# Expert-token transposes in the FFN moved from the tensor engine to 16-bit-plane DMA transposes, with routing scratch regrouped into one shared region

A Trainium2 kernel in raw Bass, reviewed for correctness before it was run.

## The reference

~~~python
import numpy as np
import jax
import jax.numpy as jnp
def _softmax(x, axis=-1):
    return jax.nn.softmax(x, axis=axis)
def _gelu(x):
    return jax.nn.gelu(x, approximate=True)
def _silu(x):
    return jax.nn.silu(x)
def _sigmoid(x):
    return jax.nn.sigmoid(x)
def _layernorm(x, axis=-1, eps=1e-05):
    m = jnp.mean(x, axis=axis, keepdims=True)
    v = jnp.var(x, axis=axis, keepdims=True)
    return (x - m) / jnp.sqrt(v + eps)
def _scatter_add(tgt, idx, src, axis=0):
    return tgt.at[idx].add(src)
def _segment_sum(src, seg, n):
    return jax.ops.segment_sum(src, seg, n)
kernel_name = 'mk_macaron_d1_jaxref_r4_24a286'
def setup_inputs(seed: int=0):
    np.random.seed(seed)
    _w = jnp.asarray
    def _L0_attn_setup():
        import jax, jax.numpy as jnp
        import numpy as np
        import math
        B, T, D, H = (4, 512, 256, 16)
        HD = D // H
        ROPE_BASE = 10000.0
        def apply_rope(x):
            t, hd = (x.shape[2], x.shape[3])
            half = hd // 2
            theta = 1.0 / ROPE_BASE ** (jnp.arange(0, hd, 2, dtype=jnp.float32) / hd)
            pos = jnp.arange(1, t + 1, dtype=jnp.float32)
            ang = pos[:, None] * theta[None, :]
            ang = jnp.concatenate([ang, ang], axis=-1)
            sin, cos = (jnp.sin(ang), jnp.cos(ang))
            rot = jnp.concatenate([-x[..., half:], x[..., :half]], axis=-1)
            return x * cos[None, None, :, :] + rot * sin[None, None, :, :]
        key = jax.random.key(seed)
        ks = jax.random.split(key, 9)
        s = 1.0 / math.sqrt(D)
        return {'x': jax.random.normal(ks[0], (B, T, D), dtype=jnp.float32), 'Wq': jax.random.normal(ks[1], (D, D), dtype=jnp.float32) * s, 'bq': jax.random.normal(ks[2], (D,), dtype=jnp.float32) * 0.01, 'Wk': jax.random.normal(ks[3], (D, D), dtype=jnp.float32) * s, 'bk': jax.random.normal(ks[4], (D,), dtype=jnp.float32) * 0.01, 'Wv': jax.random.normal(ks[5], (D, D), dtype=jnp.float32) * s, 'bv': jax.random.normal(ks[6], (D,), dtype=jnp.float32) * 0.01, 'Wo': jax.random.normal(ks[7], (D, D), dtype=jnp.float32) * s, 'bo': jax.random.normal(ks[8], (D,), dtype=jnp.float32) * 0.01}
    _L0_attn_in = _L0_attn_setup()
    def _L0_ffn_setup():
        import jax, jax.numpy as jnp
        import numpy as np
        B, S, D = (4, 1024, 256)
        E, F_EXP = (16, 512)
        F_C = 2.0
        F_SH = 512
        key = jax.random.key(seed)
        ks = jax.random.split(key, 8)
        s = 0.02
        return {'hidden_states': jax.random.normal(ks[0], (B, S, D), jnp.float32), 'gate_w': jax.random.normal(ks[1], (E, D), jnp.float32) * s, 'Wg': jax.random.normal(ks[2], (E, F_EXP, D), jnp.float32) * s, 'Wu': jax.random.normal(ks[3], (E, F_EXP, D), jnp.float32) * s, 'Wd': jax.random.normal(ks[4], (E, D, F_EXP), jnp.float32) * s, 'Ws_g': jax.random.normal(ks[5], (F_SH, D), jnp.float32) * s, 'Ws_u': jax.random.normal(ks[6], (F_SH, D), jnp.float32) * s, 'Ws_d': jax.random.normal(ks[7], (D, F_SH), jnp.float32) * s}
    _L0_ffn_in = _L0_ffn_setup()
    _d = {'L0_attn_x': _L0_attn_in['x'], 'L0_attn_Wq': _L0_attn_in['Wq'], 'L0_attn_bq': _L0_attn_in['bq'], 'L0_attn_Wk': _L0_attn_in['Wk'], 'L0_attn_bk': _L0_attn_in['bk'], 'L0_attn_Wv': _L0_attn_in['Wv'], 'L0_attn_bv': _L0_attn_in['bv'], 'L0_attn_Wo': _L0_attn_in['Wo'], 'L0_attn_bo': _L0_attn_in['bo'], 'L0_ffn_gate_w': _L0_ffn_in['gate_w'], 'L0_ffn_Wg': _L0_ffn_in['Wg'], 'L0_ffn_Wu': _L0_ffn_in['Wu'], 'L0_ffn_Wd': _L0_ffn_in['Wd'], 'L0_ffn_Ws_g': _L0_ffn_in['Ws_g'], 'L0_ffn_Ws_u': _L0_ffn_in['Ws_u'], 'L0_ffn_Ws_d': _L0_ffn_in['Ws_d']}
    _x0 = _d['L0_attn_x']
    _d['L0_attn_x'] = jax.random.normal(jax.random.fold_in(jax.random.key(seed), 1), (2, 2048, 256), dtype=_x0.dtype)
    del _x0
    return _d
def reference(L0_attn_x, L0_attn_Wq, L0_attn_bq, L0_attn_Wk, L0_attn_bk, L0_attn_Wv, L0_attn_bv, L0_attn_Wo, L0_attn_bo, L0_ffn_gate_w, L0_ffn_Wg, L0_ffn_Wu, L0_ffn_Wd, L0_ffn_Ws_g, L0_ffn_Ws_u, L0_ffn_Ws_d):
    def _L0_attn_ref(x, Wq, bq, Wk, bk, Wv, bv, Wo, bo):
        import jax, jax.numpy as jnp
        import numpy as np
        import math
        B, T, D, H = (4, 512, 256, 16)
        HD = D // H
        ROPE_BASE = 10000.0
        def apply_rope(x):
            t, hd = (x.shape[2], x.shape[3])
            half = hd // 2
            theta = 1.0 / ROPE_BASE ** (jnp.arange(0, hd, 2, dtype=jnp.float32) / hd)
            pos = jnp.arange(1, t + 1, dtype=jnp.float32)
            ang = pos[:, None] * theta[None, :]
            ang = jnp.concatenate([ang, ang], axis=-1)
            sin, cos = (jnp.sin(ang), jnp.cos(ang))
            rot = jnp.concatenate([-x[..., half:], x[..., :half]], axis=-1)
            return x * cos[None, None, :, :] + rot * sin[None, None, :, :]
        b, t, d = x.shape
        h, hd = (H, HD)
        q = x @ Wq.T + bq
        k = x @ Wk.T + bk
        v = x @ Wv.T + bv
        split = lambda z: z.reshape(b, t, h, hd).transpose(0, 2, 1, 3)
        q, k, v = (split(q), split(k), split(v))
        q = apply_rope(q)
        k = apply_rope(k)
        scale = math.sqrt(hd)
        att = jnp.einsum('bhqd,bhkd->bhqk', q, k) / scale
        mask = jnp.tril(jnp.ones((t, t), dtype=bool))
        att = jnp.where(mask[None, None, :, :], att, -jnp.inf)
        att = jax.nn.softmax(att, axis=-1)
        y = jnp.einsum('bhqk,bhkd->bhqd', att, v)
        y = y.transpose(0, 2, 1, 3).reshape(b, t, d)
        y = y @ Wo.T + bo
        return y
    def _L0_ffn_ref(hidden_states, gate_w, Wg, Wu, Wd, Ws_g, Ws_u, Ws_d):
        import jax, jax.numpy as jnp
        import numpy as np
        B, S, D = (4, 1024, 256)
        E, F_EXP = (16, 512)
        F_C = 2.0
        F_SH = 512
        b, s, d = hidden_states.shape
        e = gate_w.shape[0]
        cap = int(s * F_C / e)
        logits = jnp.einsum('bsd,ed->bse', hidden_states, gate_w)
        scores = jax.nn.softmax(logits, axis=-1).transpose(0, 2, 1)
        topk_w, topk_idx = jax.lax.top_k(scores, cap)
        x_tok = jnp.take_along_axis(hidden_states[:, None, :, :], topk_idx[..., None], axis=2)
        g = jnp.einsum('becd,efd->becf', x_tok, Wg)
        u = jnp.einsum('becd,efd->becf', x_tok, Wu)
        h = jax.nn.gelu(g, approximate=False) * u
        eo = jnp.einsum('becf,edf->becd', h, Wd) * topk_w[..., None]
        offs = (jnp.arange(b) * s)[:, None, None]
        flat_idx = (topk_idx + offs).reshape(-1)
        flat = jnp.zeros((b * s, d), hidden_states.dtype)
        flat = flat.at[flat_idx].add(eo.reshape(-1, d))
        out = flat.reshape(b, s, d)
        gs = jnp.einsum('bsd,fd->bsf', hidden_states, Ws_g)
        us = jnp.einsum('bsd,fd->bsf', hidden_states, Ws_u)
        shared = jnp.einsum('bsf,df->bsd', jax.nn.gelu(gs, approximate=False) * us, Ws_d)
        return out + shared
    x = L0_attn_x
    x = x + 0.5 * _L0_ffn_ref(_layernorm(x, axis=-1), L0_ffn_gate_w, L0_ffn_Wg, L0_ffn_Wu, L0_ffn_Wd, L0_ffn_Ws_g, L0_ffn_Ws_u, L0_ffn_Ws_d)
    x = x + _L0_attn_ref(_layernorm(x, axis=-1), L0_attn_Wq, L0_attn_bq, L0_attn_Wk, L0_attn_bk, L0_attn_Wv, L0_attn_bv, L0_attn_Wo, L0_attn_bo)
    x = x + 0.5 * _L0_ffn_ref(_layernorm(x, axis=-1), L0_ffn_gate_w, L0_ffn_Wg, L0_ffn_Wu, L0_ffn_Wd, L0_ffn_Ws_g, L0_ffn_Ws_u, L0_ffn_Ws_d)
    return x
_drawn_inputs = setup_inputs
def setup_inputs(seed=0):
    import zlib
    import numpy as np
    out = dict(_drawn_inputs(seed))
    spreads = {}
    factors = {'L0_attn_bq': 58.644,
     'L0_attn_bk': 64.0,
     'L0_attn_bv': 5.7,
     'L0_attn_bo': 16.242,
     'L0_ffn_gate_w': 8.0,
     'L0_ffn_Wg': 8.0,
     'L0_ffn_Wu': 8.0,
     'L0_ffn_Wd': 8.0,
     'L0_ffn_Ws_g': 4.386,
     'L0_ffn_Ws_u': 5.078,
     'L0_ffn_Ws_d': 4.747}
    for name, (base, spread) in spreads.items():
        noise = np.random.default_rng([zlib.crc32(name.encode()), seed]).standard_normal(out[name].shape)
        drawn = base * np.exp(spread * noise) if base else spread * noise
        out[name] = jnp.asarray(drawn.astype(out[name].dtype))
    for name, factor in factors.items():
        out[name] = (out[name] * factor).astype(out[name].dtype)
    return out
~~~

## The kernel before

This version passed the check below.

Parts that the change does not touch are left out, as marked.

~~~python
import itertools
from contextlib import ExitStack
import numpy as np
B, S, D = 2, 2048, 256
N = B * S
P = 128
NT = N // P
TPB = S // P
NQ = NT // 4
E, F = 16, 512
CAP = S * 2 // E
H, HD = 16, 16
VW = HD + 1
DC = D // P
FC = F // P
ROW = D + E
WQ = 16
EPS = 1e-5
SAFE_NORMS = 14000.0
XQ_AT = 100 * 1024
EARLY = 2
WARM = 16
EO_AT, TRIG_AT = 164 * 1024, 132 * 1024 + 32
LEAD_AT = 16 * 1024
QKV_AT = 216 * 1024
COLUMNS_AT = (32 * 1024, 64 * 1024)
TURNED_EARLY = 3
RAW_AT = 150 * 1024
AHEAD, READY, APART = 4, 7, 6
LOADS = 30
BIASED = 62
TURNED = 16
NBITS = 30
ROWS_RING = 4
# ... lines 35 to 38 left out
class Signal:
    def __init__(self, sem, by):
        self.sem, self.by, self.base, self.total = sem, by, 0, 0
    def part(self, ins, amount):
        ins.then_inc(self.sem, amount)
        self.total += amount
# ... lines 45 to 106 left out
class Planner:
    EXP, EXP_ENDS, SCORED, VALUED, FREED = 0.905, 1.03, 0.21, 0.1, 0.08
    DRAIN, KEYS, SCORES, ROWS, VALUES, PIECE = 0.114, 0.12, 0.213, 0.026, 0.427, 0.78
    COPY, ADD, MASK, MASK_IN, MASK_OUT = 3.0, 1.5, 0.65, 0.1, 0.8
    WAITING, LATE, WIDTH, RUN = 0.6, 2.0, 100, 3
# ... lines 112 to 225 left out
        piece_at = {st[1]: p for st, p in zip(put, self.pieces)}
        split_at = {st[2]: p[:2] for st, p in zip(put, self.pieces) if st[2] is not None}
        return slot, split_at, piece_at, {p: st[3] for st, p in zip(put, self.pieces)}
class Program:
    def __init__(self, nc, ins, out):
        import concourse.bass as bass
        from concourse import mybir
        self.nc, self.bass, self.ins, self.out = nc, bass, ins, out
        self.f32, self.f32r = mybir.dt.float32, mybir.dt.float32r
        self.bf16, self.f16, self.i32 = mybir.dt.bfloat16, mybir.dt.float16, mybir.dt.int32
        self.ACT, self.ALU, self.AX = mybir.ActivationFunctionType, mybir.AluOpType, mybir.AxisListType
        def dram(name, shape):
            return nc.dram_tensor(name, shape, self.f32, kind="Internal").ap()
        self.x1 = dram("x_after_ffn1", [N, D])
        self.x2 = dram("x_after_attn", [N, D])
        self.table = dram("token_table", [N, ROW])
        self.qk = [dram(n, [B * H * 2 * HD, S]) for n in ("q_rows", "k_rows")]
        self.shift = dram("shift", [B * H, 2, S])
    def counter(self, name, by=1):
        if name not in self.signals:
            self.signals[name] = Signal(self.own.sem(name), by)
        return self.signals[name]
    def region(self, st, name, size):
        at = self.nc.sbuf_base + -self.nc.sbuf_base % 32
        st.sb(name, [P, size // 4])
# ... lines 251 to 255 left out
    def scope(self):
# ... lines 257 to 259 left out
        st.sb = lambda name, shape, dt=self.f32: st.enter_context(nc.sbuf_tensor(tag + name, shape, dt))
        st.ps = lambda name, shape, dt=self.f32: st.enter_context(nc.psum_tensor(tag + name, shape, dt))
        st.sem = lambda name: st.enter_context(nc.semaphore(tag + name))
# ... lines 263 to 266 left out
    def load_stack(self, eng, dst, a, b, head, sem):
        tab, ds = self.head_rows(a, b), self.bass.ds
        for lo, n in ((0, 2 * HD), (2 * HD, HD)) if a == 0 else ((0, HD), (HD, 2 * HD)):
            eng.dma_start(dst[lo:lo + n, :].bitcast(self.f32), tab[0:n, ds(head - b * H, 1), :]).then_inc(sem, 16)
    def product3(self, pe, out, w_hi, w_lo, x_hi, x_lo, start, stop):
        pe.matmul(out, w_hi, x_hi, start=start, stop=False)
        pe.matmul(out, w_hi, x_lo, start=False, stop=False)
        return pe.matmul(out, w_lo, x_hi, start=False, stop=stop)
    def load_constants(self, st):
# ... lines 276 to 281 left out
        G = P // WQ
# ... lines 283 to 340 left out
    def make_constants(self, g):
# ... lines 342 to 345 left out
        g.tensor_tensor(self.gate[:, :, at + E:at + 2 * E], self.raw_gate[:, :, :], self.gate[:, :, at:at + E].bitcast(self.f32),
                        ALU.subtract).then_inc(self.s_const, 1)
    def make_masks(self, g):
        g.wait_ge(self.s_masks, 48)
# ... lines 350 to 356 left out
    def ffn(self, x, out, first=0, ready=0, lead=False):
        nc, ALU, ACT, AX, bass = self.nc, self.ALU, self.ACT, self.AX, self.bass
        f32, f32r, bf16 = self.f32, self.f32r, self.bf16
        J, NI, W = NQ, NQ + E, 4 * P
        KN = 6
        with self.scope() as t:
            KB = 1024
# ... lines 364 to 367 left out
            raw = [t.sb("raw_g", [P, DC, F]), t.sb("raw_u", [P, DC, F])]
            assert nc.sbuf_base == base + COLUMNS_AT[0] and COLUMNS_AT[1] == COLUMNS_AT[0] + 32 * KB
            columns_at = [region(f"columns{h}", 32 * KB) for h in range(2)]
            raw.append(t.sb("raw_d", [P, FC, D]))
            assert nc.sbuf_base == base + XQ_AT
            hidden_at = region("hidden", 32 * KB)
            weights_at.append(region("weights1", 24 * KB))
            XT = [self.columns[h][:, :, :, :] for h in range(2)]
            wts = [weights_at[k]("wts", [P, 6, DC * F], f32r) for k in range(2)]
            if lead:
                wts += [columns_at[h]("wts", [P, 6, DC * F], f32r, 8 * KB) for h in range(2)]
            xn_all = weights_at[0]("xn", [P, KN, 4, D], f32)
            hT = [hidden_at(f"hT{h}", [P, 2, FC, W], f32r, 16 * KB * h) for h in range(2)]
            xq_all = hidden_at("xq", [P, J, 4, D], f32)
            gl, hf = t.sb("gl", [P, 2, W]), t.sb("hf", [P, 2, W])
            assert nc.sbuf_base == base + EO_AT
            region("eo", 8 * KB)
            eo = self.eo
            xr = t.sb("xr", [P, 2, 4, ROW])
            wt = t.sb("wt", [P, 2, 4])
            scores = t.sb("scores", [P, 4, B, 4, E])
            rows = t.sb("rows", [P, 4, P])
            idx = t.sb("idx", [P, E, B, CAP // P], self.i32)
            st6, mv = t.sb("st6", [P, 2, 4, 6]), t.sb("mv", [P, 2, 4, 2])
            std, rstd, shift = (t.sb(n_, [P, 2, 4]) for n_ in ("std", "rstd", "shift"))
            mx = t.sb("mx", [P, NT])
            cand, either, drop = (t.sb(n_, [P, 1], self.i32) for n_ in ("cand", "either", "drop"))
            warm = t.sb("warm", [1, 1])
            ge, cnt = t.sb("ge", [P, 4 * P], bf16), t.sb("cnt", [P, 1], self.f16)
            pGU = t.ps("pGU", [P, 4, W])
            pD = t.ps("pD", [P, 2, 2, D])
            pX, pC = t.ps("pX", [P, W]), t.ps("pC", [P, W])
            spare = xr[:, :, :, :].rearrange("p k q w -> p k (q w)")
            mean = pC[:, 0:2 * 4 * 2].rearrange("p (k j w) -> p k j w", k=2, j=4) if lead else mv
            lg, dif, ex = (spare[:, k, o:o + NT * E].rearrange("p (t e) -> p t e", e=E)
# ... lines 403 to 445 left out
            s_so = [sig(f"shared_out{k}", 16) for k in range(2)]
            s_rows = [sig(f"gathered{k}", 64) for k in range(2)]
            s_sc = [sig(f"scattered{k}", 64) for k in range(2)]
            s_lg, s_lgT = sig("pe_lg"), sig("act_lgT")
            s_LT, s_L, s_turned, s_T, s_G, s_U, s_D, s_tot, s_rpe = (sig("pe_" + n_) for n_ in
                ("LT", "L", "rows", "T", "G", "U", "D", "tot", "route"))
            s_std, s_xn, s_xh, s_ex, s_gelu, s_hh, s_wh = (sig("act_" + n_) for n_ in
                ("std", "xn", "xh", "ex", "gelu", "hh", "wh"))
            s_st6, s_mv, s_rstd, s_shift, s_xl, s_soft, s_rowed, s_mul, s_hl, s_ev, s_wl, s_wt, s_dif, s_cnt, s_v, s_go, s_hot, s_idx = (
                sig("dve_" + n_) for n_ in ("stats", "mv", "rstd", "shift", "xl", "soft", "rows", "mul", "hl", "ev", "wl", "wt",
                                            "dif", "cnt", "route", "go", "hot", "idx"))
            s_wls, s_whs = sig("pool_wl"), sig("pool_wh")
            lowered = lambda n: 2 * n - (4 if ready else 0)
            left = lambda q: q - 2 if ready and q < 5 else q - 1
            s_Dq, s_evq = sig("pe_last_D"), sig("dve_last_ev")
            last_banks = (pD[:, 0, 0, :], pX[:, 0:D], pD[:, 1, 0, :], pC[:, 0:D])
            own_bank = lambda q: last_banks[q if lead else (1, 3, 0, 2)[q]]
            hooks = [(1, h) for h in "cfg"] + [(s, h) for s in range(2, J + 1) for h in "abcdefg"]
            search = {at: n for n, at in enumerate(hooks[:NBITS])}
            TE = TPB * E
            G = P // WQ
            NG = E // G
            FAR, ROUND = 4096.0, float(3 << 22)
            diag = t.sb("diag", [P, B * E])
            thr, need = t.sb("thr", [P, B, E]), t.sb("need", [P, B, E])
            gt, eq, sel = (t.sb(n_, [P, B, TPB, E], bf16) for n_ in ("gt", "eq", "sel"))
            TG = 4
            NTG = TPB // TG
            in_group = t.sb("in_group", [P, B, NTG, E], bf16)
            hi, lo = t.sb("hi", [P, B * TE], bf16), t.sb("lo", [P, B * TE], bf16)
            own = t.sb("own", [P, B, NG, WQ, G])
            found = t.sb("found", [P, B, NG, 2, G])
            best = t.sb("best", [P, 1], self.i32)
            rank, quot = spare[:, 0, 0:B * TE], spare[:, 0, B * TE:2 * B * TE]
            fits = spare[:, 1, 0:B * TE].rearrange("p (b t e) -> p b t e", b=B, e=E)
            mine = spare[:, 1, B * TE:2 * B * TE].rearrange("p (c w g) -> p c w g", w=8, g=G)
            hot_hi = columns_at[0]("hot_hi", [P, TPB * NG, WQ, G], self.f16)
            hot_lo = columns_at[0]("hot_lo", [P, WQ, TE], self.f16, 8 * KB)
            tok = columns_at[1]("tok", [P, WQ, TE], self.f16)
            flat = lambda a_: a_[:, :, :, :].rearrange("p b t e -> p (b t e)")
            by_expert = pC[:, 0:B * E].rearrange("p (b e) -> p b e", e=E)
# ... lines 487 to 528 left out
            def digits(v):
# ... lines 530 to 532 left out
                link(v, v.scalar_tensor_tensor(lo[:, :], quot, -float(WQ), rank, ALU.mult, ALU.add))
            def one_hot(v, hot, part, b):
                for w_ in range(WQ):
                    src = part[:, b * TE:(b + 1) * TE]
# ... lines 537 to 598 left out
            R = J - 2
# ... lines 600 to 614 left out
            def split_lo(eng, k, w, by):
                by.done(eng.tensor_tensor(weight(k, w, 1), raw[w][:, :, :], weight(k, w, 0).bitcast(f32), ALU.subtract))
            def on_sync(sp):
                def load_x(q):
                    s_x[q].done(sp.dma_start(xq(q), xv[q]))
                def load_weight(e, w):
                    s_wl.wait(sp, 3 * (e - 1) + w + 1)
                    s_raw[w].done(sp.dma_start(raw[w][:, :, :], expert_src[w][e]))
                def load_residual(d):
                    s_so[d % 2].wait(sp, d // 2)
                    s_res[d % 2].done(sp.dma_start(eo[:, d % 2, :, :], xv[d]))
                for q in range(J):
                    if q >= first and not ready:
                        load_x(q)
                    if lead and q == 4:
                        self.load_masks(sp)
                for w in range(3):
                    s_raw[w].done(sp.dma_start(raw[w][:, :, :], shared_src[w]))
                if ready:
                    self.store_last(sp)
                    for k in range(4):
# ... lines 636 to 648 left out
                load_residual(3)
                load_residual(4)
                load_residual(5)
                load_weight(1, 0)
                load_residual(6)
                load_residual(7)
                load_weight(1, 1)
                load_weight(1, 2)
                for e in range(2, E):
                    for w in range(3):
                        load_weight(e, w)
                if lead:
                    self.load_projection_weights(sp)
                    s_wl.wait(sp, 3 * E)
                    for k in range(2):
                        s_so[k].wait(sp, J // 2 + 1)
                    for q in range(2):
                        self.counter(f"proj_x_lead{q}", 16).done(sp.dma_start(self.lead_x[q][:, :, :], ov[q]))
                    s_D.wait(sp, 2 * (NI - 1))
                    for k in range(S // W):
                        part = slice(k * W, (k + 1) * W)
                        self.counter("proj_trig" if k else "proj_trig_first", 16).done(sp.dma_start(self.trig[:, :, part], self.ins["c_rope"][:, :, part]))
                else:
                    for k in range(2):
                        s_sc[k].wait(sp, E // 2 - (1 - k) / 2)
                        s_so[k].wait(sp, J // 2 + 1)
            def on_tensor(t_):
                def turn_x(q):
# ... lines 677 to 680 left out
                    else:
                        t_.wait_ge(*self.s_norm.at(q + 1))
                    s_xh.wait(t_, 2 * left(q))
                    if ready and left(q) <= 2:
                        t_.wait_ge(*self.lowered[left(q) - 1])
                    else:
                        s_xl.wait(t_, lowered(left(q)))
                    for j in range(4):
                        for c in range(DC):
                            m = t_.transpose(pT(q, c)[:, j * P:(j + 1) * P], row(q, j, slice(c * P, (c + 1) * P)), self.ident[:, :])
                    s_LT.done(m)
                def logits(q):
                    if ready and q < 2:
                        t_.wait_ge(*self.lowered[q])
                    else:
                        t_.wait_ge(*s_xl.at(lowered(q + 1)))
                    b, r = q // 4, q % 4
                    if ready and r == 0:
# ... lines 699 to 719 left out
                def gu(s, f, hook={}, h=None):
                    i = s - 1
                    n, k, col = number(s, f, h), slot(i), column(i)
                    if f == 0:
                        s_xl.wait(t_, lowered(max(i + 1, J)))
                        if i < J:
                            t_.wait_ge(*s_wls.at(2))
# ... lines 727 to 798 left out
                    s_ev.wait(t_, 2 * d)
                    t_.wait_ge(*s_hl.at(4 * d + 2 * FC - 1))
                    last_row(d, 2, range(FC - 1))
                    t_.wait_ge(*s_hl.at(4 * d + 2 * FC))
                    last_row(d, 2, range(FC - 1, FC))
                    last_row(d, 3, range(FC))
                def turn(item, c):
                    if c == 0:
                        s_rows[item % 2].wait(t_, (item - J) // 2 + 1)
                    if item > J:
                        s_xl.wait(t_, lowered(item - 1) + c + 1)
                    for q in range(4):
                        m = t_.transpose(turned(c)[:, q * P:(q + 1) * P], xr[:, item % 2, q, c * P:(c + 1) * P], self.ident[:, :])
                    s_T.done(m)
                if lead:
                    t_.wait_ge(self.s_ident, 16)
                for q in range(J + 2):
                    if (TURNED_EARLY if ready else 0) <= q < J:
                        turn_x(q)
                    if q >= 2:
# ... lines 819 to 839 left out
                down(J + 1, 0)
                turn(J, 0)
                turn(J, 1)
                down(J + 1, 1)
                for s in range(J + 1, NI + (2 if lead else 0)):
                    if s <= NI:
                        gu(s, 0)
                        if lead and s == NI:
                            down(s, 0)
                            down(s, 1)
                        gu(s, 1)
                    if s < NI:
                        turn(s, 0)
                        turn(s, 1)
                    if s > NI:
                        last_down(NI - 1)
                    elif s > J + 1 and not (lead and s == NI):
                        down(s, 0)
                        down(s, 1)
                    if s <= NI:
                        gu(s, 2)
                        gu(s, 3)
                if not lead:
# ... lines 863 to 867 left out
            def on_scalar(a):
# ... lines 869 to 880 left out
                        s_LT.wait(a, q - KN + 1)
                    for j in range(4):
                        m = a.activation(xn(q)[:, j, :], xq(q)[:, j, :], ACT.Identity, bias=shift[:, n % 2, j:j + 1],
                                         scale=rstd[:, n % 2, j:j + 1])
                    s_xn.done(m)
                def columns(q):
                    a.wait_ge(*s_LT.at(q + 1))
                    for c in range(DC):
                        s_xh.done(a.activation(XT[0][:, q, c, :], pT(q, c), ACT.Copy))
                def gathered(item):
                    s_U.wait(a, 4 * (item - 1))
                    for c in range(DC):
                        s_T.wait(a, 2 * (item - J) + c + 1)
                        s_xh.done(a.activation(XT[0][:, column(item), c, :], turned(c), ACT.Copy))
                def logits_out(b):
                    a.wait_ge(*s_L.at((J // B) * (b + 1)))
                    s_lg.wait(a, b)
                    s_lgT.done(a.activation(lgT, pL(b), ACT.Copy))
                def exps(b):
                    a.wait_ge(*s_dif.at(b + 1))
# ... lines 901 to 912 left out
                def split(item, w):
# ... lines 914 to 918 left out
                    elif slot(item) >= 2:
                        s_U.wait(a, 4 * J)
                    elif w < 2:
                        s_U.wait(a, 4 * (item - 1))
                    else:
                        s_D.wait(a, 2 * (item - 1))
# ... lines 925 to 950 left out
                a.wait_ge(*s_xn.at(J - ready))
                for s in range(1, NI + 1):
                    if s == NI and not lead:
                        for h in range(2):
                            for f in range(FC):
                                hidden(s, f, h)
                        continue
                    if s == J + 1:
                        gathered(J)
                    if J < s < NI - (2 if lead else 0):
                        split(s, 0)
                        split(s, 1)
                    hidden(s, 0)
                    if lead and s == NI:
                        s_D.wait(a, 2 * (NI - 3))
                        s_wl.wait(a, 3 * E)
                        self.counter("proj_w", 16).wait(a, 2)
                        s_wh.done(a.activation(self.lead_w[0][:, :, :], self.qkv_raw[:, :, :], ACT.Copy))
                    hidden(s, 1)
                    if lead and s == NI - 2:
                        split(s, 2)
                        split(s + 1, 0)
                    if J - 3 <= s < J:
                        split(J, s - J + 3)
                    if J < s < NI:
                        gathered(s)
                    if J < s < NI - (2 if lead else 0):
                        split(s, 2)
                    if lead and s == NI - 3:
                        split(s + 1, 0)
                        split(s + 1, 1)
                    if lead and s == NI - 2:
                        split(s + 1, 1)
                        split(s + 1, 2)
                    hidden(s, 2)
# ... lines 986 to 995 left out
            def on_vector(v):
# ... lines 997 to 1027 left out
                def low_columns(q):
                    for c in range(DC):
                        v.wait_ge(*s_xh.at(2 * q + c + 1))
                        s_xl.done(v.tensor_tensor(XT[1][:, q, c, :], pT(q, c), XT[0][:, q, c, :].bitcast(f32), ALU.subtract))
                def softmax_in(b):
# ... lines 1033 to 1069 left out
                def mul(s, f, h=None):
                    n, cut = number(s, f, h), piece_of(h)
                    v.wait_ge(*s_gelu.at(n + 1))
                    v.wait_ge(*s_U.at(n + 1))
                    s_hh.wait(v, n - 1)
                    s_hl.wait(v, n - 1)
                    s_mul.done(v.tensor_tensor(hf[:, f % 2, cut], gl[:, f % 2, cut], pU(f % 2)[:, cut], ALU.mult))
                def low(s, f, h=None):
                    i = s - 1
                    n, cut = number(s, f, h), piece_of(h)
                    v.wait_ge(*s_hh.at(n + 1))
                    s_hl.done(v.tensor_tensor(hT[1][:, i % 2, f, cut], hf[:, f % 2, cut], hT[0][:, i % 2, f, cut].bitcast(f32), ALU.subtract))
                def gathered(item):
                    for c in range(DC):
                        v.wait_ge(*s_xh.at(2 * item + c + 1))
                        s_xl.done(v.tensor_tensor(XT[1][:, column(item), c, :], turned(c),
                                                  XT[0][:, column(item), c, :].bitcast(f32), ALU.subtract))
                def evacuate(s, h):
                    d = s - 2
                    k = d % 2
                    if h == 0:
                        if d < J:
# ... lines 1092 to 1103 left out
                    s_ev.done(m)
                def evacuate_last(d, rows=range(4)):
                    k = d % 2
                    s_sc[k].wait(v, (d - J) // 2)
# ... lines 1108 to 1156 left out
                def last_steps(s):
# ... lines 1158 to 1172 left out
                    mul(s, 1)
                    if s == NI - 2:
                        split(s, 2)
                    if s < NI:
                        low(s, 0)
                    low(s, 1)
                    if s == NI - 2:
                        split(s + 1, 0)
                    if s < NI:
                        gathered(s)
                        if s < NI - 1:
                            split(s if s == NI - 3 else s + 1, 1)
                        evacuate(s, 0)
                        evacuate(s, 1)
                        gate_weights(s)
                        if s < NI - 1:
                            split(s if s == NI - 3 else s + 1, 2)
                    if s == NI - 3:
                        split(s + 1, 0)
# ... lines 1192 to 1271 left out
                for s in range(J + 1, NI + 2):
# ... lines 1273 to 1275 left out
                    if s >= NI:
                        if s == NI:
                            last_item(s)
                        continue
                    split(s, 0)
                    mul(s, 0)
                    mul(s, 1)
                    low(s, 0)
                    low(s, 1)
                    gathered(s)
                    split(s, 1)
                    if s > J + 1:
                        evacuate(s, 0)
                        evacuate(s, 1)
                    gate_weights(s)
                    split(s, 2)
                    mul(s, 2)
                    mul(s, 3)
                    low(s, 2)
                    low(s, 3)
            def on_gpsimd(g):
                def gather(item):
                    k, e = item % 2, item - J
                    if e >= 2:
                        s_T.wait(g, 2 * (e - 1))
                        s_wt.wait(g, e - 1)
                    self.settle(g)
                    for q in range(4):
                        s_rows[k].part(g.indirect_dma_start(xr[:, k, q, :], None, self.table[:, :],
                                                            bass.IndirectOffsetOnAxis(place_of(item, q), 0)), 16)
                def scatter(item):
                    k, e = item % 2, item - J
                    if e == 0:
                        for n_ in range(2):
                            s_so[n_].wait(g, J // 2)
                    elif item == NI - 1:
                        for n_ in range(2):
                            s_so[n_].wait(g, J // 2 + 1)
                    else:
                        s_sc[1 - k].wait(g, (e - 1) // 2 + 1)
# ... lines 1316 to 1376 left out
    def projections(self, st, x):
        nc, ALU, ACT, bass, AX = self.nc, self.ALU, self.ACT, self.bass, self.AX
        f32, f32r, bf16, sig = self.f32, self.f32r, self.bf16, self.counter
        J, W, KS = NQ, 4 * P, ROWS_RING
        with self.scope() as t:
# ... lines 1382 to 1422 left out
            POOL_LOW = 2 * J - 4
            FILL = 24
            REST_AFTER = ((6, 0), (6, 1), (6, 1), (7, 0))
            HEAD_AFTER = ((4, 0), (4, 1), (5, 0), (5, 1))
# ... lines 1427 to 1430 left out
            def on_sync(sp):
                def load(q):
                    if q == 3:
                        s_T.wait(sp, 2)
                    else:
                        s_xn.wait(sp, q - 2)
# ... lines 1437 to 1470 left out
            def on_tensor(t_):
                def turn(q):
                    t_.wait_ge(*s_xn.at(q + 1))
                    for c in range(DC):
                        s_xl.wait(t_, 2 * (q - 1) + c + 1)
                        for j in range(4):
                            m = t_.transpose(pX[:, c, j * P:(j + 1) * P], xn[:, q % 2, j, c * P:(c + 1) * P], self.ident[:, :])
                        s_T.done(m)
                def rows(n):
                    q, k = n // 4, n % 4
                    t_.wait_ge(*s_xl.at(2 * (q + 1)))
                    s_sq.wait(t_, n - 2)
                    s_turn.wait(t_, n - 2)
# ... lines 1484 to 1488 left out
                def first_rows():
                    cols = slice(0, P)
                    for c in range(DC):
                        t_.wait_ge(*s_xh.at(c + 1))
                        for h in range(2):
                            t_.matmul(pQ[:, 0, :], w[h][:, c, cols], xT[0][:, 0, c, :], start=(c, h) == (0, 0), stop=False)
                    for c in range(DC):
                        t_.wait_ge(*s_xl.at(c + 1))
                        m = t_.matmul(pQ[:, 0, :], w[0][:, c, cols], xT[1][:, 0, c, :], start=False, stop=c == DC - 1)
                    s_Q.done(m)
                def values(q, halves=range(2)):
                    for r in halves:
                        s_ve.wait(t_, 2 * (q - 1) + r + 1)
# ... lines 1502 to 1544 left out
            def on_scalar(a):
# ... lines 1546 to 1549 left out
                def normalize(q):
                    s_shift.wait(a, q)
                    s_T.wait(a, 2 * (q - 1))
                    for j in range(4):
                        m = a.activation(xn[:, q % 2, j, :], xq(q)[:, j, :], ACT.Identity, bias=shift[:, q % 2, j:j + 1],
                                         scale=rstd[:, q % 2, j:j + 1])
                    s_xn.done(m)
                def columns(q):
                    s_V.wait(a, 2 * (q - 1))
                    for c in range(DC):
                        a.wait_ge(*s_T.at(2 * q + c + 1))
                        s_xh.done(a.activation(xT[0][:, q % 2, c, :], pX[:, c, :], ACT.Copy))
                def square(n):
# ... lines 1563 to 1566 left out
                def high(n):
                    a.wait_ge(*(s_y.at(n + 1) if n < 2 * J - 1 else s_last_y.at(1)))
                    self.s_rows[n % KS].wait(a, n // KS)
                    s_hi.done(a.activation(half[0][:, n % KS, :, :], turns[n % 3][:, 0:2, :], ACT.Copy))
                def value(q, halves=range(2)):
                    for r in halves:
                        a.wait_ge(*s_V.at(2 * q + r + 1))
# ... lines 1574 to 1605 left out
            def on_vector(v):
# ... lines 1607 to 1631 left out
                def low_columns(q):
                    for c in range(DC):
                        v.wait_ge(*s_xh.at(2 * q + c + 1))
                        s_xl.done(v.tensor_tensor(xT[1][:, q % 2, c, :], pX[:, c, :], xT[0][:, q % 2, c, :].bitcast(f32), ALU.subtract))
                def rotate(n):
# ... lines 1637 to 1731 left out
    def exact_shift(self):
        nc, ALU, ACT, bass, AX = self.nc, self.ALU, self.ACT, self.bass, self.AX
        KR, NEG = 3 * HD, -1e30
        OFF = S - P
        with self.scope() as t:
# ... lines 1737 to 1760 left out
            def on_sync(sp):
                def run(sp):
                    sp.wait_ge(*self.s_kept.at(2 * NQ))
                    sp.wait_ge(*self.s_last.at(2 * NQ - self.POOL_LOW))
                    for n in range(ROWS_RING):
                        self.s_rows[n].wait(sp, self.stored(2 * NQ, n))
                    for pair in range(2):
                        self.s_ld[0][pair].wait(sp, 1)
                    def head(b, h):
                        sp.wait_ge(s_go, h + 1)
                        self.load_stack(sp, qa, 0, b, h, s_ld)
                        self.load_stack(sp, ka, 1, b, h, s_ld)
                        dve_h.wait(sp, "lo", h)
                        sp.dma_start(self.shift.rearrange("h c (t p) -> h t c p", p=P)[h],
                                     halves[:, :, :].bitcast(self.f32)).then_inc(s_st, 16)
                    heads(sp, head)
                    sp.wait_ge(s_st, 16 * B * H)
# ... lines 1778 to 1790 left out
            def on_vector(v):
                def run(v):
# ... lines 1793 to 1796 left out
                    def head(b, h):
# ... lines 1798 to 1808 left out
                        dve_h.done(v.tensor_scalar(halves[:, 0, :], pM[:, 0:P], -1.0, None, ALU.mult), "hi")
                        dve_h.wait(v, "hi", h)
                        dve_h.done(v.scalar_tensor_tensor(halves[:, 1, :], pM[:, 0:P], -1.0,
                                                          halves[:, 0, :].bitcast(self.f32), ALU.mult, ALU.subtract), "lo")
# ... lines 1813 to 1816 left out
            def on_tensor(t_):
                def run(t_):
                    t_.wait_ge(s_mask, 2)
                    t_.wait_ge(s_ident, 1)
                    def head(b, h):
                        with t_.Fori(0, TPB) as q:
                            dve_t.wait(t_, "query", h * TPB + q)
                            for c in range(S // 512):
                                o = pS[:, c * 512:(c + 1) * 512]
# ... lines 1826 to 1828 left out
                            pe_t.done(m, "scores")
                        dve_t.wait(t_, "max", h * TPB + (TPB - 1))
                        pe_h.done(t_.transpose(pM[:, 0:P], mx[:, :], self.ident[:, :]), "turned")
                    heads(t_, head)
# ... lines 1833 to 1835 left out
    def load_head(self, sp, g, hh, cols, loaded):
        k, pair, base = g % 2, hh // 2, 64 * (hh % 2)
        if hh == 0:
            for n in range(ROWS_RING):
                self.s_rows[n].wait(sp, self.stored(2 * NQ // B if g < 4 else 2 * NQ, n))
        head = g * 4 + hh
        for a_, dst in enumerate((self.sq, self.sk)):
# ... lines 1843 to 1852 left out
    def attention(self, x, out):
        nc, ALU, ACT, bass = self.nc, self.ALU, self.ACT, self.bass
        f32, f32r, sig = self.f32, self.f32r, self.counter
        NG, GH = B * H // 4, 4
        QB = S // 512
        KR = 3 * HD + 2
        GB = NG // B
        NR = 4
        RING = 3
        FILLED = 0
        with self.scope() as t:
# ... lines 1864 to 1892 left out
            NU = len(units)
# ... lines 1894 to 1928 left out
            NW = slot[-1] + 1
# ... lines 1930 to 1983 left out
            def on_sync(sp):
# ... lines 1985 to 1996 left out
                for n in range(ROWS_RING):
                    self.s_rows[n].wait(sp, self.stored(2 * NQ, n))
                for m in range(4):
                    residual(m)
# ... lines 2001 to 2015 left out
                for w in range(NW):
# ... lines 2017 to 2022 left out
                    if w == ahead_at:
                        sp.wait_ge(*s_S.at(over[NG - 2] + 1))
                        for q in range(AHEAD):
                            self.s_ahead.done(sp.dma_start(self.xn_ahead[:, q, :, :], table[q]))
# ... lines 2027 to 2034 left out
            def on_tensor(t_):
                def operands(j, kt, h, e, lo):
                    g, qb = blocks[j]
                    rows = slice(64 * e, 64 * e + KR)
# ... lines 2039 to 2090 left out
                def project(m_, c, r):
# ... lines 2092 to 2097 left out
                    else:
                        s_free.wait(t_, n_)
                        t_.wait_ge(*s_copy.at(piece_behind[m_, c, r] + 1))
                        to = pO[:, piece_behind[m_, c, r] % 2, :]
# ... lines 2102 to 2137 left out
                for q in range(2):
                    t_.wait_ge(*s_xh.at(DC * (q + 1)))
                    for c in range(DC):
                        s_sub.done(t_.matmul(pT(q, c), minus[:, :], self.columns[0][:, q, c, :], start=False, stop=True,
# ... lines 2142 to 2186 left out
            def on_vector(v):
                blocks_of = lambda a_: a_.rearrange("p (k d) -> p k d", d=2 * HD)
                flat = lambda a_: a_.rearrange("p k d -> p (k d)")
                def turn(j, part=slice(0, 512)):
                    v.wait_ge(*s_O.at(final[j] + 1))
                    s_y.wait(v, j)
                    s_copy.done(v.transpose(tO[:, part], pO[:, j % 2, part]))
                def heads_of(j, part=slice(0, 16), again=0):
                    g, qb = blocks[j]
                    c = (g % GB) // 2
                    if j == 0:
                        for k in range(ROWS_RING):
                            self.s_rows[k].wait(v, self.stored(2 * NQ, k))
                    if g >= GB:
                        v.wait_ge(*s_yq.at(split_no[qb, c] + 1))
# ... lines 2202 to 2205 left out
                    s_y.done(v.tensor_tensor(yb[:, c, qb, part, of:of + HD], blocks_of(tO[:, :])[:, part, 0:HD],
                                             rs[:, j % 2, part].unsqueeze(2).to_broadcast([P, part.stop - part.start, HD]), ALU.mult))
                def split(m, c, part=slice(0, 512), again=0):
                    k = split_no[m, c]
                    if k >= 1:
# ... lines 2211 to 2297 left out
                def low_columns(q):
                    for c in range(DC):
                        v.wait_ge(*s_xh.at(2 * q + c + 1))
                        s_xl.done(v.tensor_tensor(self.columns[1][:, q, c, :], pT(q, c), self.columns[0][:, q, c, :].bitcast(f32), ALU.subtract))
                low_columns(2)
# ... lines 2303 to 2358 left out
def layout(inputs):
# ... lines 2360 to 2370 left out
    HF = HD // 2
# ... lines 2372 to 2390 left out
def kernel(**inputs):
# ... lines 2392 to 2396 left out
    ins = {n: nc.dram_tensor(n, a.shape, mybir.dt.from_np(a.dtype), kind="ExternalInput").ap()
           for n, a in arrays.items()}
    out = nc.dram_tensor("out", [N, D], mybir.dt.float32, kind="ExternalOutput").ap()
# ... lines 2400 to 2403 left out
~~~

## The change

The gathered token rows of every expert after the first no longer go through TensorE and PSUM. ScalarE splits each fp32 row into a low and a high uint16 plane, the sync queue transposes the planes with the DMA crossbar, and ScalarE interleaves them back into fp32 columns. From these the f32r high part is rounded and VectorE subtracts for the low part. Routing temporaries that are dead by then share one 10 KiB region with the two plane buffers, and the rejoined columns sit where the low columns will be written.

~~~diff
--- before.py
+++ after.py
@@ -231,9 +231,9 @@
         import concourse.bass as bass
         from concourse import mybir
         self.nc, self.bass, self.ins, self.out = nc, bass, ins, out
         self.f32, self.f32r = mybir.dt.float32, mybir.dt.float32r
-        self.bf16, self.f16, self.i32 = mybir.dt.bfloat16, mybir.dt.float16, mybir.dt.int32
+        self.bf16, self.f16, self.i32, self.u16 = mybir.dt.bfloat16, mybir.dt.float16, mybir.dt.int32, mybir.dt.uint16
         self.ACT, self.ALU, self.AX = mybir.ActivationFunctionType, mybir.AluOpType, mybir.AxisListType
         def dram(name, shape):
             return nc.dram_tensor(name, shape, self.f32, kind="Internal").ap()
         self.x1 = dram("x_after_ffn1", [N, D])
@@ -375,8 +375,9 @@
             XT = [self.columns[h][:, :, :, :] for h in range(2)]
             wts = [weights_at[k]("wts", [P, 6, DC * F], f32r) for k in range(2)]
             if lead:
                 wts += [columns_at[h]("wts", [P, 6, DC * F], f32r, 8 * KB) for h in range(2)]
+            joined = columns_at[1]("joined", [P, 2, DC, W], f32)
             xn_all = weights_at[0]("xn", [P, KN, 4, D], f32)
             hT = [hidden_at(f"hT{h}", [P, 2, FC, W], f32r, 16 * KB * h) for h in range(2)]
             xq_all = hidden_at("xq", [P, J, 4, D], f32)
             gl, hf = t.sb("gl", [P, 2, W]), t.sb("hf", [P, 2, W])
@@ -385,9 +386,12 @@
             eo = self.eo
             xr = t.sb("xr", [P, 2, 4, ROW])
             wt = t.sb("wt", [P, 2, 4])
             scores = t.sb("scores", [P, 4, B, 4, E])
-            rows = t.sb("rows", [P, 4, P])
+            routing_at = region("routing", 10 * KB)
+            rows = routing_at("rows", [P, 4, P], f32)
+            planes = routing_at("planes", [P, 4, 2 * D], self.u16)
+            turned_planes = routing_at("turned_planes", [P, 2, DC, W], self.u16, 4 * KB)
             idx = t.sb("idx", [P, E, B, CAP // P], self.i32)
             st6, mv = t.sb("st6", [P, 2, 4, 6]), t.sb("mv", [P, 2, 4, 2])
             std, rstd, shift = (t.sb(n_, [P, 2, 4]) for n_ in ("std", "rstd", "shift"))
             mx = t.sb("mx", [P, NT])
@@ -454,8 +458,9 @@
             s_st6, s_mv, s_rstd, s_shift, s_xl, s_soft, s_rowed, s_mul, s_hl, s_ev, s_wl, s_wt, s_dif, s_cnt, s_v, s_go, s_hot, s_idx = (
                 sig("dve_" + n_) for n_ in ("stats", "mv", "rstd", "shift", "xl", "soft", "rows", "mul", "hl", "ev", "wl", "wt",
                                             "dif", "cnt", "route", "go", "hot", "idx"))
             s_wls, s_whs = sig("pool_wl"), sig("pool_wh")
+            s_planes, s_planes_turned, s_joined = sig("planes"), sig("planes_turned", 64), sig("act_joined")
             lowered = lambda n: 2 * n - (4 if ready else 0)
             left = lambda q: q - 2 if ready and q < 5 else q - 1
             s_Dq, s_evq = sig("pe_last_D"), sig("dve_last_ev")
             last_banks = (pD[:, 0, 0, :], pX[:, 0:D], pD[:, 1, 0, :], pC[:, 0:D])
@@ -467,14 +472,14 @@
             NG = E // G
             FAR, ROUND = 4096.0, float(3 << 22)
             diag = t.sb("diag", [P, B * E])
             thr, need = t.sb("thr", [P, B, E]), t.sb("need", [P, B, E])
-            gt, eq, sel = (t.sb(n_, [P, B, TPB, E], bf16) for n_ in ("gt", "eq", "sel"))
+            gt, eq, sel = (routing_at(n_, [P, B, TPB, E], bf16, (2 + k) * KB) for k, n_ in enumerate(("gt", "eq", "sel")))
             TG = 4
             NTG = TPB // TG
             in_group = t.sb("in_group", [P, B, NTG, E], bf16)
-            hi, lo = t.sb("hi", [P, B * TE], bf16), t.sb("lo", [P, B * TE], bf16)
-            own = t.sb("own", [P, B, NG, WQ, G])
+            hi, lo = (routing_at(n_, [P, B * TE], bf16, (5 + k) * KB) for k, n_ in enumerate(("hi", "lo")))
+            own = routing_at("own", [P, B, NG, WQ, G], f32, 7 * KB)
             found = t.sb("found", [P, B, NG, 2, G])
             best = t.sb("best", [P, 1], self.i32)
             rank, quot = spare[:, 0, 0:B * TE], spare[:, 0, B * TE:2 * B * TE]
             fits = spare[:, 1, 0:B * TE].rearrange("p (b t e) -> p b t e", b=B, e=E)
@@ -622,8 +627,15 @@
                     s_raw[w].done(sp.dma_start(raw[w][:, :, :], expert_src[w][e]))
                 def load_residual(d):
                     s_so[d % 2].wait(sp, d // 2)
                     s_res[d % 2].done(sp.dma_start(eo[:, d % 2, :, :], xv[d]))
+                def turn_planes(item):
+                    s_planes.wait(sp, item - J)
+                    s_joined.wait(sp, DC * (item - J - 1))
+                    for q in range(4):
+                        s_planes_turned.part(sp.dma_start_transpose(
+                            turned_planes[:, :, :, q * P:(q + 1) * P].rearrange("p h c t -> p (h c) t").bitcast(bf16),
+                            planes[:, q, :].bitcast(bf16)), 16)
                 for q in range(J):
                     if q >= first and not ready:
                         load_x(q)
                     if lead and q == 4:
@@ -654,10 +666,12 @@
                 load_residual(7)
                 load_weight(1, 1)
                 load_weight(1, 2)
                 for e in range(2, E):
+                    turn_planes(J + e - 1)
                     for w in range(3):
                         load_weight(e, w)
+                turn_planes(NI - 1)
                 if lead:
                     self.load_projection_weights(sp)
                     s_wl.wait(sp, 3 * E)
                     for k in range(2):
@@ -804,10 +818,8 @@
                     last_row(d, 3, range(FC))
                 def turn(item, c):
                     if c == 0:
                         s_rows[item % 2].wait(t_, (item - J) // 2 + 1)
-                    if item > J:
-                        s_xl.wait(t_, lowered(item - 1) + c + 1)
                     for q in range(4):
                         m = t_.transpose(turned(c)[:, q * P:(q + 1) * P], xr[:, item % 2, q, c * P:(c + 1) * P], self.ident[:, :])
                     s_T.done(m)
                 if lead:
@@ -847,11 +859,8 @@
                         if lead and s == NI:
                             down(s, 0)
                             down(s, 1)
                         gu(s, 1)
-                    if s < NI:
-                        turn(s, 0)
-                        turn(s, 1)
                     if s > NI:
                         last_down(NI - 1)
                     elif s > J + 1 and not (lead and s == NI):
                         down(s, 0)
@@ -886,8 +895,22 @@
                 def columns(q):
                     a.wait_ge(*s_LT.at(q + 1))
                     for c in range(DC):
                         s_xh.done(a.activation(XT[0][:, q, c, :], pT(q, c), ACT.Copy))
+                def part_planes(item):
+                    s_rows[item % 2].wait(a, (item - J) // 2 + 1)
+                    s_planes_turned.wait(a, item - J - 1)
+                    halves = xr[:, item % 2, :, 0:D].bitcast(self.u16).rearrange("p q (d h) -> p q h d", h=2)
+                    s_planes.done(a.activation(planes[:, :, :].rearrange("p q (h d) -> p q h d", h=2), halves, ACT.Copy))
+                def join_planes(item):
+                    n, col = item - J, column(item)
+                    s_planes_turned.wait(a, n)
+                    s_U.wait(a, 4 * (item - 1))
+                    for c in range(DC):
+                        s_joined.done(a.activation(joined[:, col, c, :].bitcast(self.u16).rearrange("p (t h) -> p t h", h=2),
+                                                   turned_planes[:, :, c, :].rearrange("p h t -> p t h"), ACT.Copy))
+                    s_joined.wait(a, DC * n)
+                    s_xh.part(a.activation(XT[0][:, col, :, :], joined[:, col, :, :], ACT.Copy), DC)
                 def gathered(item):
                     s_U.wait(a, 4 * (item - 1))
                     for c in range(DC):
                         s_T.wait(a, 2 * (item - J) + c + 1)
@@ -956,8 +979,10 @@
                                 hidden(s, f, h)
                         continue
                     if s == J + 1:
                         gathered(J)
+                    if J < s < NI:
+                        part_planes(s)
                     if J < s < NI - (2 if lead else 0):
                         split(s, 0)
                         split(s, 1)
                     hidden(s, 0)
@@ -972,9 +997,9 @@
                         split(s + 1, 0)
                     if J - 3 <= s < J:
                         split(J, s - J + 3)
                     if J < s < NI:
-                        gathered(s)
+                        join_planes(s)
                     if J < s < NI - (2 if lead else 0):
                         split(s, 2)
                     if lead and s == NI - 3:
                         split(s + 1, 0)
@@ -1078,8 +1103,13 @@
                     i = s - 1
                     n, cut = number(s, f, h), piece_of(h)
                     v.wait_ge(*s_hh.at(n + 1))
                     s_hl.done(v.tensor_tensor(hT[1][:, i % 2, f, cut], hf[:, f % 2, cut], hT[0][:, i % 2, f, cut].bitcast(f32), ALU.subtract))
+                def lower(item):
+                    col = column(item)
+                    v.wait_ge(*s_xh.at(2 * (item + 1)))
+                    s_xl.part(v.tensor_tensor(XT[1][:, col, :, :], joined[:, col, :, :], XT[0][:, col, :, :].bitcast(f32),
+                                              ALU.subtract), DC)
                 def gathered(item):
                     for c in range(DC):
                         v.wait_ge(*s_xh.at(2 * item + c + 1))
                         s_xl.done(v.tensor_tensor(XT[1][:, column(item), c, :], turned(c),
@@ -1178,9 +1208,9 @@
                     low(s, 1)
                     if s == NI - 2:
                         split(s + 1, 0)
                     if s < NI:
-                        gathered(s)
+                        lower(s)
                         if s < NI - 1:
                             split(s if s == NI - 3 else s + 1, 1)
                         evacuate(s, 0)
                         evacuate(s, 1)
@@ -1281,9 +1311,9 @@
                     mul(s, 0)
                     mul(s, 1)
                     low(s, 0)
                     low(s, 1)
-                    gathered(s)
+                    lower(s)
                     split(s, 1)
                     if s > J + 1:
                         evacuate(s, 0)
                         evacuate(s, 1)
@@ -1296,9 +1326,11 @@
             def on_gpsimd(g):
                 def gather(item):
                     k, e = item % 2, item - J
                     if e >= 2:
-                        s_T.wait(g, 2 * (e - 1))
+                        if e == 2:
+                            s_T.wait(g, DC)
+                        s_planes.wait(g, e - 2)
                         s_wt.wait(g, e - 1)
                     self.settle(g)
                     for q in range(4):
                         s_rows[k].part(g.indirect_dma_start(xr[:, k, q, :], None, self.table[:, :],
~~~

## The check

The check is the build for the chip, then a run in the instruction-level simulator with its race detector on. The run must end, and the outputs must be finite and agree with the reference within bounds. The ways it can end:

A. it passes
B. a data race: two accesses to the same memory (SBUF, PSUM or DRAM) that nothing orders, a PSUM bank conflict among them
C. a semaphore race: a wait that different increments can meet, or an increment or clear that is not ordered with a wait and can change what the wait sees
D. deadlock or hang: instructions wait on each other for ever, whether the build finds the cycle, the simulator stops, or the run times out
E. NaN or inf turns up in an output or on the way
F. wrong values: finite, but they differ from the reference by more than the check allows
G. a read of memory that was never written or still holds another tile's data, or an access out of bounds
H. the build refuses the kernel: no space, an operand or instruction that the hardware rules do not allow, or a check of the builder such as low-precision accumulation
I. the chip stops the program with an error

## The review, before the run

**Layout.** `halves` splits `(d h)`, so h=0 is the low half. A plane column is h·256 + c·128 + p, so 128-column block h·2+c lands in `(h c)` of `turned_planes`. The join writes `(t h)` back in the same half order. Token order `q*P + t` matches the old `turned(c)` slices. uint16 values up to 65535 pass exactly through ScalarE's fp32 path.

**Space.** `planes` is 4·512·2 = 4 KiB at 0, and `turned_planes` is 4 KiB at 4 KiB. `rows`, `gt`, `eq`, `sel`, `hi`, `lo` and `own` end at 9 KiB of 10. The plane writes follow `s_rows`, hence the gather and the index computation, which consumes those routing tensors. Part of that routing code is not shown. `idx`, `st6`, `mv` and their neighbours move up about 8 KiB. Total growth is about 1 KiB.

**`joined`.** It is 8 KiB at the base of `columns_at[1]`, so it aliases `tok` and XT[1] columns 0 and 1. It stops where `wts` begins, at 8 KiB. Its second dimension of 2 requires `column(item)` to be 0 or 1. The lead weights already confine gathered columns to that 8 KiB. `lower` is then an in-place fp32 subtract with identical access patterns. `s_U.wait(a, 4 * (item - 1))` covers the gate/up products of item-2, the last reader of that column.

**Plane buffers.**
- ACT rewrites `planes` only after `s_planes_turned.wait(a, item - J - 1)`, that is 64 per earlier item.
- SP starts the transposes after `s_planes.wait(sp, item - J)`.
- SP rewrites `turned_planes` only after `s_joined.wait(sp, DC * (item - J - 1))`.
- The four DMAs share one semaphore, but every wait is for a full 64, and the next four start only after the join. No partial sum can satisfy a wait.

**Counts.**
- `s_xh` and `s_xl` still rise by 2 per item, now in one step. `lower` waits for 2(item+1), and `gu` waits for even totals only. The odd wait in `turn` is removed.
- `s_T` now stops at 2. `gathered(J)` and the e==2 gather need exactly that.
- From e=3, `s_planes.wait(g, e - 2)` covers item-2, the previous user of that `xr` slot. `s_wt` still covers the gate-weight read.
- SP issues J+1 to J+14 in the loop and `turn_planes(NI - 1)` after it: 15 items, matching ACT's J < s < NI.

**Deadlock.** SP blocks in `turn_planes(J+n)` before `load_weight(n+1, ·)`. Iteration J+n needs expert n's weights, which are already queued ahead.
- The lead tail splits item NI-1 part 0 before `join_planes(NI-2)`. Its load sits behind `turn_planes(NI-2)`, which needs `part_planes(NI-2)` at the start of that iteration and `join_planes(NI-3)` of the iteration before.
- ACT now waits for gather(s) at the start of iteration s. The old DVE `gathered(s)` already preceded `evacuate(s, ·)`, so gather(s) cannot depend on that evacuation. No cycle appears.

**Transpose rules.** The dtype is 2-byte, there are 128 partitions, the destination is SBUF and offsets are 256-byte multiples. All transposes are on the SP queue. The Trainium skill's DMA page (DMA: Bandwidth & Descriptors) warns about two transposing streams, and only one exists here.

**Least trusted place.** This is `planes[:, q, :].bitcast(bf16)`. Low fp32 halves are close to random bits, so about 1 in 256 is a bf16 NaN or infinity pattern, hundreds per item. A transpose moves bits, so the result is unharmed. A finiteness check on DMA data viewed as bf16 would stop the run. Next come builder limits: the 3-D transpose destination, `bitcast` from 4 to 2 bytes on a strided slice, and compute increments of 2. The last doubt is the shifted small tensors against the tail of attention, whose code is hidden.

PSUM only loses users: `pX` and `pC` are no longer written by the transposes of later items.

A 48, B 8, C 2, D 4, E 19, F 4, G 2, H 12, I 1.

Forecast: A

## The result

The version produced NaN or inf.

~~~text
NonfiniteError: routing_planes_114_115 has 131 nan elements, 0.19989013671875%
~~~

## The repair

A later version passed the same check. Against the failing version:

~~~diff
--- before.py
+++ after.py
@@ -627,20 +627,20 @@
                     s_raw[w].done(sp.dma_start(raw[w][:, :, :], expert_src[w][e]))
                 def load_residual(d):
                     s_so[d % 2].wait(sp, d // 2)
                     s_res[d % 2].done(sp.dma_start(eo[:, d % 2, :, :], xv[d]))
                 def turn_planes(item):
                     s_planes.wait(sp, item - J)
                     s_joined.wait(sp, DC * (item - J - 1))
                     for q in range(4):
                         s_planes_turned.part(sp.dma_start_transpose(
-                            turned_planes[:, :, :, q * P:(q + 1) * P].rearrange("p h c t -> p (h c) t").bitcast(bf16),
-                            planes[:, q, :].bitcast(bf16)), 16)
+                            turned_planes[:, :, :, q * P:(q + 1) * P].rearrange("p h c t -> p (h c) t"),
+                            planes[:, q, :]), 16)
                 for q in range(J):
                     if q >= first and not ready:
                         load_x(q)
                     if lead and q == 4:
                         self.load_masks(sp)
                 for w in range(3):
                     s_raw[w].done(sp.dma_start(raw[w][:, :, :], shared_src[w]))
                 if ready:
                     self.store_last(sp)
~~~

## Why

**The cause.** `part_planes` splits each fp32 row of `xr` into two uint16 planes: `halves = xr[:, item % 2, :, 0:D].bitcast(self.u16).rearrange("p q (d h) -> p q h d", h=2)`. In each row of `planes`, 256 elements are the low 16 bits of fp32 numbers and 256 are the high 16 bits. As uint16 these are ordinary integers.

`turn_planes` then hands the same bytes to the DMA under a float type: `planes[:, q, :].bitcast(bf16)`, with `.bitcast(bf16)` on the destination too. A low half is the tail of an fp32 mantissa. Read as bf16, its bits fall on the sign, exponent and mantissa fields, and some patterns have an all-ones exponent with a nonzero mantissa. That is a NaN.

**The numbers.** One transpose reads `planes[:, q, :]`, which is 128 × 512 = 65536 elements. The message reports 131, and 131 / 65536 = 0.19989013671875 %, so the checked operand has exactly the size of one such slice. The name `routing_planes_114_115` points to `planes` in the region `routing`.

- Half of the slice, 32768 elements, is low halves.
- Of the 65536 bf16 patterns, 2 × 127 = 254 are NaN.
- With near-random mantissa tails the expected count is 32768 × 254 / 65536 = 127. The run found 131.
- The high halves of finite fp32 numbers never have an all-ones exponent, so they add none.

The count also speaks against an unwritten buffer, which the simulator fills with NaN throughout. The ACT instruction in `part_planes` writes all of `planes`, and SP waits for it with `s_planes.wait(sp, item - J)`.

**Order of events.** ACT writes the planes as uint16, where no value can be NaN. SP passes its wait and issues the transposes. The run stops over a `planes` operand seen as bf16. Nothing after that point, neither `join_planes` nor `lower`, is needed to explain the message.

**The repair.** It removes the two `.bitcast(bf16)` calls, one on the destination and one on the source. Both operands are then uint16, as the buffers were declared. The element width, access patterns, byte counts and semaphores are unchanged. Both removed calls belong together: leaving one would give the two sides different dtypes, and a cast in a DMA is allowed only from GpSimd, by the Trainium skill's page "DMA: Bandwidth & Descriptors". A version with only one removed was not run.

The repair describes the data truthfully, so it is more than silencing. No wrong number is shown to have been computed under the old view: by the code the transpose moves 16-bit patterns, and the rejoined fp32 values should be the same bits. The later version's pass shows that the layout, the joins and the counts hold under the uint16 view. The other lines printed in the repair are context and play no part.

**Not settled.** The message does not say which of the four slices or which item was checked. It also does not say whether the check ran on the source alone or would have fired on the destination as well.

## On a chip

Probably only the checker objects: the operands keep one 2-byte dtype on both sides, so the transpose has no cast to make and should move the bits unchanged. This rests on the code and on the DMA skill page, which describes the transpose as reordering data and gives its dtype as 2-byte, naming bf16 and fp16. It does not name uint16, the dtype of the repair, and nothing shown runs either version, or NaN patterns in a transpose, on a chip.

## The review in hindsight

The review named the cause and chose another letter. It singled out `planes[:, q, :].bitcast(bf16)` as the least trusted place, gave "about 1 in 256 is a bf16 NaN or infinity pattern, hundreds per item", and wrote "A finiteness check on DMA data viewed as bf16 would stop the run." It still gave A 48 and E 19.

What went wrong is the weight given to that check. "A transpose moves bits, so the result is unharmed" is sound as far as the result goes, but it does not bear on E, which covers NaN "in an output or on the way".

The arithmetic made the matter close to certain once such a check exists: 32768 / 256 = 128 non-finite patterns expected in every slice of near-random low halves, so such data could hardly slip through. The code also offered a hint: the buffers are declared `self.u16`, and only the DMA line recasts them to a float type.

The rest of the review, on layout, counts, aliasing and ordering, agrees with the later pass.

## What to carry to other kernels

When raw bits, such as the halves of a wider float, are moved through an instruction, prefer an integer dtype that the instruction accepts and carries exactly; a float view of arbitrary bits can contain NaN patterns even when the move is exact. Check the width too: 16-bit integers fit a compute engine's fp32 arithmetic, but integers converted to fp32 are exact only below 2^24, so 32-bit patterns may not survive it. Look for a `bitcast` to a float type on data that is not that float, and estimate the rate: 254 of the 65536 bf16 patterns are NaN. A check for finite values can act on an intermediate operand, so an unharmed final result does not clear such a line.
